# A change to a kernel

A Trainium2 kernel in raw Bass. Each change is traced through the code before it is run; then its result is given, and at the end why.

## The inputs

From the reference program:

~~~python
kernel_name = 'mk_adj_preln_d2_adj_r2_87eb56'
_drawn_inputs = setup_inputs
def setup_inputs(seed: int=0):
    np.random.seed(seed)
    _w = jnp.asarray
    def _rec_inputs():
        import jax
        import jax.numpy as jnp
        _gk = jax.random.key(seed)
        x = -9.806e-05 + 1 * jax.random.normal(jax.random.fold_in(_gk, 1), (4096, 64), jnp.float32)
        _a = jax.random.bernoulli(jax.random.fold_in(_gk, 2), 0.000488281, (4096, 4096))
        adj = _a.astype(jnp.int32)
        return (x, adj)
    x, adj = _rec_inputs()
    def _L0_gnn_setup():
        import jax, jax.numpy as jnp
        import numpy as np
        ALPHA = 0.2
        NEG_BIG = -9000000000000000.0
        key = jax.random.key(seed)
        k1, k2, k3, k4, k5 = jax.random.split(key, 5)
        N, M, F_in, F_out = (4096, 4096, 64, 64)
        item_embs = jax.random.normal(k1, (N, F_in), dtype=jnp.float32)
        entity_embs = jax.random.normal(k2, (M, F_in), dtype=jnp.float32)
        adj = jax.random.randint(k3, (N, M), 0, 2, dtype=jnp.int32)
        W = jax.random.normal(k4, (F_in, F_out), dtype=jnp.float32)
        a = jax.random.normal(k5, (2 * F_out, 1), dtype=jnp.float32)
        return {'item_embs': item_embs, 'entity_embs': entity_embs, 'adj': adj, 'W': W, 'a': a}
    _L0_gnn_all = _L0_gnn_setup()
    _L0_gnn_in = {k: v for k, v in _L0_gnn_all.items() if k in ('entity_embs', 'W', 'a')}
    del _L0_gnn_all
    def _L1_gnn_setup():
        import jax, jax.numpy as jnp
        import numpy as np
        ALPHA = 0.2
        NEG_INF = -9000000000000000.0
        key = jax.random.key(seed)
        k1, k2, k3, k4 = jax.random.split(key, 4)
        N, F_IN, F_OUT = (512, 64, 64)
        h = jax.random.normal(k1, (N, F_IN), dtype=jnp.float32)
        adj = jax.random.randint(k2, (N, N), 0, 2, dtype=jnp.int32)
        lim_W = 1.414 * np.sqrt(6.0 / (F_IN + F_OUT))
        W = jax.random.uniform(k3, (F_IN, F_OUT), minval=-lim_W, maxval=lim_W, dtype=jnp.float32)
        lim_a = 1.414 * np.sqrt(6.0 / (2 * F_OUT + 1))
        a = jax.random.uniform(k4, (2 * F_OUT, 1), minval=-lim_a, maxval=lim_a, dtype=jnp.float32)
        return {'h': h, 'adj': adj, 'W': W, 'a': a}
    _L1_gnn_all = _L1_gnn_setup()
    _L1_gnn_in = {k: v for k, v in _L1_gnn_all.items() if k in ('W', 'a')}
    del _L1_gnn_all
    return {'x': x, 'adj': adj, 'L0_gnn_entity_embs': _L0_gnn_in['entity_embs'], 'L0_gnn_W': _L0_gnn_in['W'], 'L0_gnn_a': _L0_gnn_in['a'], 'L1_gnn_W': _L1_gnn_in['W'], 'L1_gnn_a': _L1_gnn_in['a']}
def setup_inputs(seed=0):
    import zlib
    import numpy as np
    out = dict(_drawn_inputs(seed))
    spreads = {}
    factors = {}
    for name, (base, spread) in spreads.items():
        noise = np.random.default_rng([zlib.crc32(name.encode()), seed]).standard_normal(out[name].shape)
        drawn = base * np.exp(spread * noise) if base else spread * noise
        out[name] = jnp.asarray(drawn.astype(out[name].dtype))
    for name, factor in factors.items():
        out[name] = (out[name] * factor).astype(out[name].dtype)
    return out
~~~

## The kernel

This version passes the check below. Parts that the changes do not touch are left out, as marked.

~~~python
import concourse.bass as bass
from concourse import mybir
from contextlib import ExitStack
N = 4096
F = 64
P = 128
TILES = N // P
GT = 4
GROUPS = TILES // GT
ROWS = 13
CODES = -(-P // ROWS)
POS = CODES * P
POSBITS = 11
VALID = float(1 << POSBITS)
SEG = 64
NSEG = POS // SEG
TOP = 24
CH = 3
ENTRIES = CH * P
NCH = CH * GT
VF = F + 2
MROWS = CODES * ROWS
BIG = 1.0e30
FLOOR = -1.0e20
SLOPE = 0.2
EPS = 1e-5
NEWTON = 3
def const_columns():
    at, where = 0, {}
    for name, width in (("ident", P), ("code", CODES), ("before", P), ("tile", GT), ("block", 1),
                        ("slot", ENTRIES), ("entry", CH), ("top", TOP), ("group", CODES), ("bit", ROWS)):
        where[name] = (at, at + width)
        at += width
    return where, at
def graph_attention(nc, x, adj, ent, W0, a0, W1, a1, consts, places, tab0, tab1, out):
    fp32 = mybir.dt.float32
    bf16 = mybir.dt.bfloat16
    i32 = mybir.dt.int32
# ... lines 39 to 46 left out
    tab = [tab0, tab1]
    ctx = ExitStack()
    with ctx:
        def sb(name, shape, dt=fp32):
            return ctx.enter_context(nc.sbuf_tensor(name, shape, dt))
        def ps(name, shape):
            return ctx.enter_context(nc.psum_tensor(name, shape, fp32))
        def sem(name):
            return ctx.enter_context(nc.semaphore(name))
# ... lines 56 to 63 left out
        before = sb("before", [P, P], bf16)
        bit_w = sb("bit_w", [P, ROWS], i32)
# ... lines 66 to 72 left out
        W1e = sb("W1e", [F, VF])
# ... lines 74 to 79 left out
        V = [sb("V0", [P, TILES, VF]), sb("V1", [P, TILES, VF])]
        s = [sb("s0", [P, TILES]), sb("s1", [P, TILES])]
        sumV = [sb("sumV0", [P, F + 1]), sb("sumV1", [P, F + 1])]
        A = sb("A", [P, GT, N], i32)
# ... lines 84 to 95 left out
        R = sb("R", [P, ENTRIES])
        Xbd = sb("Xbd", [P, GT, TOP + 2])
        dist = sb("dist", [P, NCH])
        hit = sb("hit", [P, NCH, TOP])
        keyi = sb("keyi", [P, NCH], i32)
        grp = sb("grp", [P, NCH], i32)
        col = sb("col", [P, NCH], i32)
        code = sb("code", [P, NCH], i32)
        biti = sb("biti", [P, NCH, ROWS], i32)
        bitb = sb("bitb", [P, NCH, ROWS], bf16)
        grpb = sb("grpb", [P, NCH, CODES], bf16)
        mask = sb("mask", [P, NCH, MROWS], bf16)
# ... lines 108 to 115 stand in the diff
        E2 = sb("E2", [P, GT, ENTRIES])
        PT = sb("PT", [P, NCH, P])
        Mx = sb("Mx", [P, GT])
        Mc = sb("Mc", [P, GT])
        sM = sb("sM", [P, GT])
# ... lines 121 to 127 stand in the diff
        neg = sb("neg", [P, GT, F])
        en = sb("en", [P, GT, F])
        y = sb("y", [P, GT, F])
        outs = [sb("outa", [P, GT, F]), sb("outb", [P, GT, F])]
        sT = dist[:, 0:1]
# ... lines 133 to 142 left out
        work = ps("work", [P, 3, 512])
        kbank = ps("kbank", [P, 512])
        offs = low[:, 2, 400:401]
        entp = low[:, 2, 0:NCH * (TOP + 2)].rearrange("p (c g k) -> p c g k", c=CH, g=GT)
        nps = sums[:, 0:GT * (F + 1)].rearrange("p (t f) -> p t f", t=GT)
        whp = kbank[:, 0:GT * VF].rearrange("p (t f) -> p t f", t=GT)
# ... lines 149 to 157 left out
        keyps_ready = sem("keyps_ready")
        keys_copied = sem("keys_copied")
        keys_used = sem("keys_used")
        cnt_ready = sem("cnt_ready")
        offs_ready = sem("offs_ready")
# ... lines 163 to 169 stand in the diff
        sum_ready = sem("sum_ready")
        sum_copied = sem("sum_copied")
        tab_out = sem("tab_out")
        h1_ready = sem("h1_ready")
        h1t_ready = sem("h1t_ready")
        h1t_copied = sem("h1t_copied")
        wh_ready = sem("wh_ready")
        v1_copied = sem("v1_copied")
        row_done = sem("row_done")
        out_ready = sem("out_ready")
        stored = [sem("stored0"), sem("stored1")]
# ... lines 181 to 183 left out
        rows_in = [[sem(f"rows_in{L}{k}") for k in range(2)] for L in range(2)]
        def pair(name):
            return [sem(f"{name}_l0"), sem(f"{name}_l1")]
        wt_ready, wps_ready, bias_ready, exps_done = pair("wt_ready"), pair("wps_ready"), pair("bias_ready"), pair("exps_done")
        p_ready, pps_ready, pt_ready, nv_done = pair("p_ready"), pair("pps_ready"), pair("pt_ready"), pair("nv_done")
        neg_ready, elu_done = pair("neg_ready"), pair("elu_done")
# ... lines 190 to 193 left out
        def alone(eng):
            eng.sem_inc(passed, 1)
# ... lines 196 to 205 left out
        def bc(ap, axis, n):
            v = ap.unsqueeze(axis)
            shape = list(v.shape)
            shape[axis] = n
            return v.broadcast_to(shape)
        def at(buf, q, n=GT):
            if isinstance(q, int):
                return buf[:, q * n:(q + 1) * n]
            return buf[:, bass.ds(q * n, n)]
        def at3(buf, q, lo, hi, n=GT):
            if isinstance(q, int):
                return buf[:, q * n:(q + 1) * n, lo:hi]
            return buf[:, bass.ds(q * n, n), lo:hi]
        def positive(eng, semaphore, value):
            if not isinstance(value, int) or value > 0:
                eng.wait_ge(semaphore, value)
        def rolled(eng, first, last, body, peel):
            for v in range(first, first + peel):
                body(v, v % 2)
            mid = first + peel
            pairs = max(0, (min(last, GROUPS) - mid) // 2)
            assert mid % 2 == 0
            if pairs:
                with eng.Fori(mid // 2, mid // 2 + pairs) as i:
                    body(i * 2, 0)
# ... lines 231 to 238 stand in the diff
        block = block_ctx.enter_context(nc.Block())
        @block.sync
        def _(sp):
            sp.dma_start(cst[:, :], consts[:, :]).then_inc(in_small, 16)
            sp.dma_start(place_f[:, :], places[:, :]).then_inc(in_small, 16)
# ... lines 244 to 250 left out
            for k in range(GT):
                sp.dma_start(A[:, k, :], adj[k * P:(k + 1) * P, :]).then_inc(adj_in[k], 16)
                if k == 0:
                    sp.dma_start(xs[:, :, :], x_v).then_inc(in_x, 16)
            with sp.Fori(1, GROUPS) as q:
# ... lines 256 to 286 stand in the diff
                for c in range(CH):
                    last = nc.tensor.transpose(wps[:, t, c * P:(c + 1) * P], wT[:, c * GT + t, :], ident)
            last.then_inc(wps_ready[L], 1)
        def pe_probs(pe, L, q):
            pe.wait_ge(p_ready[L], q + 1)
            for t in range(GT):
# ... lines 293 to 303 stand in the diff
        def _(pe):
            pe.wait_ge(in_small, 128)
            pe.wait_ge(ready, 4)
            nc.tensor.transpose(sums[0:F, 0:F], W0s[:, :], ident[0:F, 0:F])
            nc.tensor.transpose(sums[0:F, F:2 * F], W1e[:, 0:F], ident[0:F, 0:F]).then_inc(pe_pre, 1)
# ... lines 309 to 313 left out
            for t in range(TILES):
                last = nc.tensor.matmul(kbank[:, 0:F + 1], ones[:, :], V[0][:, t, 0:F + 1],
                                        start=(t == 0), stop=(t == TILES - 1))
            last.then_inc(sum_ready, 1)
            pe.wait_ge(dve_pre, 2)
            pe.wait_ge(sum_copied, 1)
            def tile_codes(q, k):
                pe.wait_ge(edges_ready, q * GT + k + 1)
                positive(pe, codes_copied, q * GT + (k + 1 - 2))
                for b in range(TILES):
                    last = nc.tensor.matmul(low[:, k % 2, b * CODES:(b + 1) * CODES],
                                            edges[:, k % 2, b * P:(b + 1) * P], code_w[:, :], start=True, stop=True)
                last.then_inc(codes_done, 1)
            def offsets(q):
                pe.wait_ge(cnt_ready, q + 1)
                nc.tensor.matmul(offs, before[:, :], cntb[:, :], start=True, stop=True).then_inc(offs_ready, 1)
            def entry_list(q):
                pe.wait_ge(expand_ready, q + 1)
                for c in range(CH):
                    last = nc.tensor.matmul(entp[:, c, :, :], R[:, c * P:(c + 1) * P], Xbd[:, :, :],
                                            start=True, stop=True)
# ... lines 335 to 342 stand in the diff
                    nc.tensor.matmul(kbank[:, 0:m * P], ones2[:, :], place_w[:, g0 * P:(g0 + m) * P],
                                     start=True, stop=False)
                    for g in range(m):
                        last = nc.tensor.matmul(kbank[:, g * P:(g + 1) * P],
                                                codes[:, g0 + g, :, :].rearrange("p a b -> p (a b)"), ident,
                                                start=False, stop=(g == m - 1))
                    last.then_inc(keyps_ready, 1)
            def hidden_t(q):
                pe.wait_ge(h1_ready, q + 1)
                alone(pe)
                for t in range(GT):
                    last = nc.tensor.transpose(sums[0:F, t * P:(t + 1) * P], h1[:, t, :], ident)
# ... lines 355 to 389 stand in the diff
                                        start=(t == 0), stop=(t == TILES - 1))
            last.then_inc(sum_ready, 1)
            pe.wait_ge(over_ready, 1)
# ... lines 393 to 406 stand in the diff
                nc.scalar.activation(E1[:, t, :], wps[:, t, :], ACT.Exp, bias=bias1[:, t:t + 1])
                last = nc.scalar.activation(E2[:, t, :], wps[:, t, :], ACT.Exp, bias=bias2[:, t:t + 1], scale=SLOPE)
            last.then_inc(exps_done[L], 1)
        def act_probs(act, L, q):
            act.wait_ge(pps_ready[L], q + 1)
            positive(act, nv_done[L], q)
            for c in range(CH):
                last = nc.scalar.copy(PT[:, c * GT:(c + 1) * GT, :],
                                      pps[L][:, c, :].rearrange("p (t r) -> p t r", t=GT))
            last.then_inc(pt_ready[L], 1)
        def act_elu(act, L, q):
            act.wait_ge(neg_ready[L], q + 1)
            nc.scalar.activation(en[:, :, :], neg[:, :, :], ACT.Exp).then_inc(elu_done[L], 1)
        @block.scalar
        def _(act):
# ... lines 422 to 425 left out
            def copy_codes(q, k):
                act.wait_ge(codes_done, q * GT + k + 1)
                if k == 0:
                    positive(act, keyps_ready, q * 3)
                nc.scalar.copy(codes[:, :, k, :],
                               low[:, k % 2, 0:TILES * CODES].rearrange("p (b c) -> p c b", c=CODES)
                               ).then_inc(codes_copied, 1)
            def copy_keys(q):
                for n, g0 in enumerate(range(0, CODES, 4)):
                    m = min(4, CODES - g0)
                    act.wait_ge(keyps_ready, q * 3 + (n + 1))
                    if n == 0:
                        positive(act, keys_used, q)
                    nc.scalar.copy(keys[:, g0 * P:(g0 + m) * P], kbank[:, 0:m * P]).then_inc(keys_copied, 1)
            def copy_hidden(q):
                act.wait_ge(h1t_ready, q + 1)
                nc.scalar.copy(h1T[:, :, :], sums[0:F, :].rearrange("p (t r) -> p t r", t=GT)).then_inc(h1t_copied, 1)
            def copy_values(q):
                act.wait_ge(wh_ready, q + 1)
                nc.scalar.copy(at3(V[1], q, 0, F), whp[:, :, 0:F])
                nc.scalar.copy(at(s[1], q), whp[:, :, F])
                nc.scalar.copy(at3(V[1], q, F + 1, F + 2), whp[:, :, F + 1:F + 2]).then_inc(v1_copied, 1)
                act.wait_ge(v1_copied, q + 1)
                if isinstance(q, int):
                    dst = tab_v[1][:, q * GT:(q + 1) * GT, :]
                else:
                    dst = tab_v[1][:, bass.ds(q * GT, GT), :]
                act.dma_start(dst, at3(V[1], q, 0, VF)).then_inc(tab_out, 16)
# ... lines 454 to 491 stand in the diff
        def layernorm_relu(dve, link, src, dst, t, xc, sq, n):
            alone(dve)
            link(nc.vector.reduce_sum(t["sum"][:, :], src, X))
            link(nc.vector.tensor_scalar(t["nmean"][:, :], t["sum"][:, :], -1.0 / F, None, ALU.mult))
            link(nc.vector.tensor_tensor(xc, src, bc(t["nmean"][:, :], 2, F), ALU.add))
            link(nc.vector.tensor_tensor(sq, xc, xc, ALU.mult))
            link(nc.vector.reduce_sum(t["ssq"][:, :], sq, X))
            link(nc.vector.tensor_scalar(t["var"][:, :], t["ssq"][:, :], 1.0 / F, EPS, ALU.mult, ALU.add))
            r, v = t["rstd"][:, :], t["var"][:, :]
            ri, g = r.bitcast(i32), t["ssq"][:, :]
            link(nc.vector.tensor_scalar(ri, v.bitcast(i32), 1, None, ALU.logical_shift_right))
            link(nc.vector.tensor_scalar(ri, ri, -1.0, float(0x5F3759DF), ALU.mult, ALU.add))
            for _ in range(NEWTON):
                link(nc.vector.tensor_tensor(g, r, r, ALU.mult))
                link(nc.vector.scalar_tensor_tensor(g, g, -0.5, v, ALU.mult, ALU.mult))
# ... lines 507 to 536 stand in the diff
            link(last)
# ... lines 538 to 547 stand in the diff
            dve.wait_ge(elu_done[L], q + 1)
            link(nc.vector.scalar_tensor_tensor(y[:, :, :], hp[:, :, :], 0.0, at(xs if L == 0 else x1, q),
                                                ALU.max, ALU.add))
            if L == 0:
                xq = at(x1, q)
                link(nc.vector.scalar_tensor_tensor(xq, en[:, :, :], -1.0, y[:, :, :], ALU.add, ALU.add))
                layernorm_relu(dve, link, xq, h1[:, :, :], ln, lnc[:, :, :], lnq[:, :, :], GT).then_inc(h1_ready, 1)
            else:
                if not isinstance(q, int) or q >= 2:
                    dve.wait_ge(stored[k], (q - k) * 8)
                nc.vector.scalar_tensor_tensor(outs[k][:, :, :], en[:, :, :], -1.0, y[:, :, :],
                                               ALU.add, ALU.add).then_inc(out_ready, 1)
            link.check()
        @block.vector
        def _(dve):
# ... lines 563 to 566 left out
            nc.vector.tensor_copy(before[:, :], cst[:, where["before"][0]:where["before"][1]])
# ... lines 568 to 570 left out
            nc.vector.tensor_copy(a0b[:, :, :], a0s[:, :].unsqueeze(2).broadcast_to([F, 2, P]))
# ... lines 572 to 580 left out
            link(nc.vector.tensor_tensor(lnc0, V[0][:, :, 0:F], bc(wbc[:, 1, :], 1, TILES), ALU.mult))
# ... lines 582 to 584 left out
            link(nc.vector.tensor_tensor(lnc0, h0[:, :, :], bc(wbc[:, 0, :], 1, TILES), ALU.mult))
            link(nc.vector.reduce_sum(s[0][:, :], lnc0, X))
            def tile_edges(q, k):
                dve.wait_ge(adj_in[k], (q + 1) * 16)
                positive(dve, codes_done, q * GT + (k + 1 - 2))
                nc.vector.tensor_scalar(edges[:, k % 2, :], A[:, k, :], 0.0, None, ALU.is_gt).then_inc(edges_ready, 1)
            def best_keys(q):
                link = linker(dve, link_b1, q, LINKS_B1)
                dve.wait_ge(keys_copied, q * 3 + 3)
                alone(dve)
                for n in range(NSEG):
                    last = nc.vector.max(slots[:, n, :], keys[:, n * SEG:(n + 1) * SEG])
                last.then_inc(keys_used, 1)
# ... lines 598 to 600 left out
                for r in range(TOP // 8):
                    alone(dve)
                    link(nc.vector.max(top[:, 8 * r:8 * r + 8], flat))
                    if r < TOP // 8 - 1:
                        alone(dve)
# ... lines 606 to 610 left out
                link(nc.vector.tensor_tensor(kept[:, 0:TOP], top[:, :], isv[:, :], ALU.mult))
                nc.vector.tensor_copy(cntb[:, :], cnt[:, :]).then_inc(cnt_ready, 1)
                link.check()
            def expand(q):
# ... lines 615 to 619 left out
                link(nc.vector.tensor_scalar(over[:, 3:4], end[:, :], float(ENTRIES), 2.0 * VALID, ALU.is_gt, ALU.mult))
                link(nc.vector.tensor_tensor(over[:, 0:1], over[:, 0:1], over[:, 3:4], ALU.max))
                nc.vector.tensor_tensor(Xbd[:, :, :], bc(kept[:, :], 1, GT), bc(tile_of, 2, TOP + 2), ALU.mult)
                nc.vector.scalar_tensor_tensor(R[:, :], slot_no, end[:, 0:1], R0[:, :],
                                               ALU.is_lt, ALU.mult).then_inc(expand_ready, 1)
                link.check()
            def decode(q):
# ... lines 627 to 629 left out
                link(nc.vector.tensor_tensor(d3, bc(entry_no, 2, GT), entp[:, :, :, TOP], ALU.subtract))
                link(nc.vector.tensor_tensor(hit[:, :, :], bc(top_no, 1, NCH), bc(dist[:, :], 2, TOP), ALU.is_equal))
                e3 = entp.rearrange("p c g k -> p (c g) k")
                link(nc.vector.tensor_tensor(hit[:, :, :], hit[:, :, :], e3[:, :, 0:TOP], ALU.mult))
# ... lines 634 to 638 left out
                link(nc.vector.tensor_tensor(biti[:, :, :], bc(code[:, :], 2, ROWS), bc(bit_w[:, :], 1, NCH),
                                             ALU.bitwise_and))
                nc.vector.scalar_tensor_tensor(at(idx_all, q, NCH), e3[:, :, TOP + 1], float(P), col[:, :],
                                               ALU.mult, ALU.add).then_inc(idx_ready, 1)
                link(nc.vector.tensor_scalar(bitb[:, :, :], biti[:, :, :], 0.0, None, ALU.is_gt))
                link(nc.vector.tensor_tensor(grpb[:, :, :], bc(group_no, 1, NCH), bc(grp[:, :], 2, CODES),
                                             ALU.is_equal))
                m4 = mask[:, :, :].rearrange("p n (c r) -> p n c r", c=CODES)
                link(nc.vector.tensor_tensor(m4, bc(grpb[:, :, :], 3, ROWS), bc(bitb[:, :, :], 2, CODES), ALU.mult))
                pq = pen[:, q, :, :] if isinstance(q, int) else pen[:, bass.ds(q, 1), :, :].rearrange("p a b c -> p (a b) c")
# ... lines 649 to 679 stand in the diff
            link(nc.vector.reduce_max(end[0:1, :], sums[0:1, 384:512], X))
# ... lines 681 to 699 stand in the diff
        score = A[:, 1, :].bitcast(fp32)
        ex1 = A[:, 2, :].bitcast(fp32)
        ex2 = A[:, 3, :].bitcast(fp32)
        trow = edges[:, :, :].rearrange("p a b -> p (a b)").bitcast(fp32)
        diag = wT[:, 0, :]
        UNITS = TILES // 4
        g = {n: sem("g_" + n) for n in (
            "x_in", "adj_in", "score_ready", "diag_ready", "spread", "spread_copied", "sum_ready", "sum_copied",
            "bias_ready", "exps_done", "p_ready", "turned", "turned_copied", "values_done", "neg_ready",
            "elu_done", "h1_ready", "h1t_ready", "h1t_copied", "wh_ready", "v1_copied", "out_ready", "stored")}
        g_link = {n: sem("g_link_" + n) for n in ("a0", "a1", "b0", "b1", "c0", "c1")}
        def one(buf, t):
            return buf[:, t:t + 1] if isinstance(t, int) else buf[:, bass.ds(t, 1)]
        def one3(buf, t, lo, hi):
            return buf[:, t:t + 1, lo:hi] if isinstance(t, int) else buf[:, bass.ds(t, 1), lo:hi]
# ... lines 715 to 723 left out
        def _(sp):
            def program():
                sp.dma_start(xs[:, :, :], x_v).then_inc(g["x_in"], 16)
                for L in range(2):
                    def tile(t):
                        if L or not isinstance(t, int):
                            sp.wait_ge(g["score_ready"], L * TILES + t)
                        sp.dma_start(A[:, 0, :], adj[bass.ds(t * P, P), :]).then_inc(g["adj_in"], 16)
# ... lines 732 to 734 left out
        def _(pe):
            def program():
                for L in range(2):
                    if L:
                        pe.wait_ge(g["v1_copied"], TILES)
                        for t in range(TILES):
                            last = nc.tensor.matmul(kbank[:, 0:F + 1], ones[:, :], V[1][:, t, 0:F + 1],
                                                    start=(t == 0), stop=(t == TILES - 1))
                        last.then_inc(g["sum_ready"], 1)
# ... lines 744 to 748 left out
                    def turn(t, u):
                        if u == 0:
                            pe.wait_ge(g["p_ready"], L * TILES + t + 1)
                        if L or u or not isinstance(t, int):
                            if not (L == 0 and isinstance(t, int) and u < 2):
                                pe.wait_ge(g["turned_copied"], (L * TILES + t) * UNITS + (u - 1))
                        for b in range(4):
                            last = nc.tensor.transpose(work[:, u % 2, b * P:(b + 1) * P],
                                                       ex1[:, (4 * u + b) * P:(4 * u + b + 1) * P], ident)
                        last.then_inc(g["turned"], 1)
                    def values(t, u):
                        pe.wait_ge(g["turned_copied"], (L * TILES + t) * UNITS + (u + 1))
                        for b in range(4):
                            last = nc.tensor.matmul(nps[:, 0, :], PT[:, 4 * (u % 2) + b, :], V[L][:, 4 * u + b, 0:F + 1],
                                                    start=(u + b == 0), stop=(4 * u + b == TILES - 1))
                        last.then_inc(g["values_done"], 1)
                    def tile(t):
# ... lines 766 to 770 left out
                        if L == 0:
                            pe.wait_ge(g["h1_ready"], t + 1)
                            alone(pe)
# ... lines 774 to 780 left out
        def _(act):
            def program():
                for L in range(2):
# ... lines 784 to 786 left out
                    def spread(t):
                        act.wait_ge(g["spread"], L * TILES + t + 1)
                        nc.scalar.copy(trow[:, t * P:(t + 1) * P] if isinstance(t, int) else trow[:, bass.ds(t * P, P)],
                                       kbank[:, 0:P]).then_inc(g["spread_copied"], 1)
                    each_tile(act, spread)
                    def tile(t):
                        act.wait_ge(g["bias_ready"], L * TILES + t + 1)
                        nc.scalar.activation(ex1, score, ACT.Exp, bias=bias1[:, 0:1])
                        nc.scalar.activation(ex2, score, ACT.Exp, bias=bias2[:, 0:1], scale=SLOPE
                                             ).then_inc(g["exps_done"], 1)
                        for u in range(UNITS):
                            act.wait_ge(g["turned"], (L * TILES + t) * UNITS + (u + 1))
                            if not (L == 0 and isinstance(t, int) and u < 2):
                                act.wait_ge(g["values_done"], (L * TILES + t) * UNITS + (u - 1))
                            nc.scalar.copy(PT[:, 4 * (u % 2):4 * (u % 2) + 4, :],
                                           work[:, u % 2, :].rearrange("p (b r) -> p b r", b=4)
                                           ).then_inc(g["turned_copied"], 1)
                        act.wait_ge(g["neg_ready"], L * TILES + t + 1)
                        nc.scalar.activation(en[:, 0, :], neg[:, 0, :], ACT.Exp).then_inc(g["elu_done"], 1)
                        if L == 0:
# ... lines 807 to 809 left out
                            nc.scalar.copy(one3(V[1], t, 0, F), whp[:, 0:1, 0:F])
                            nc.scalar.copy(one(s[1], t), whp[:, 0, F:F + 1])
                            nc.scalar.copy(one3(V[1], t, F + 1, F + 2), whp[:, 0:1, F + 1:F + 2]
                                           ).then_inc(g["v1_copied"], 1)
                        else:
                            act.wait_ge(g["out_ready"], t + 1)
                            act.dma_start(out[bass.ds(t * P, P), :], outs[0][:, 0, :]).then_inc(g["stored"], 16)
                    each_tile(act, tile, 1)
                act.wait_ge(g["stored"], 16 * TILES)
            general(act, program)
        @block.vector
        def _(dve):
            def program():
                dve.wait_ge(g["x_in"], 16)
                for L in range(2):
                    if L:
                        dve.wait_ge(g["v1_copied"], TILES)
                    def spread(t):
                        if L or not isinstance(t, int):
                            dve.wait_ge(g["spread_copied"], L * TILES + t)
                        nc.vector.tensor_scalar(diag, ident, one3(V[L], t, F + 1, F + 2).rearrange("p a b -> p (a b)"),
                                                None, ALU.mult).then_inc(g["diag_ready"], 1)
                    each_tile(dve, spread, 1)
                    dve.wait_ge(g["spread_copied"], (L + 1) * TILES)
                    def tile(t):
                        link = linker(dve, g_link[f"a{L}"], t, 7)
                        dve.wait_ge(g["adj_in"], (L * TILES + t + 1) * 16)
                        nc.vector.tensor_scalar(score, A[:, 0, :], 0.0, -BIG, ALU.is_le, ALU.mult
                                                ).then_inc(g["score_ready"], 1)
                        dve.wait_ge(g["score_ready"], L * TILES + t + 1)
# ... lines 840 to 852 stand in the diff
                        link(nc.vector.scalar_tensor_tensor(y[:, 0:1, :], hp[:, 0:1, :], 0.0, one3(xs, t, 0, F),
                                                            ALU.max, ALU.add))
                        if L == 0:
                            link(nc.vector.scalar_tensor_tensor(one3(xs, t, 0, F), en[:, 0:1, :], -1.0, y[:, 0:1, :],
                                                                ALU.add, ALU.add))
                            layernorm_relu(dve, link, one3(xs, t, 0, F), h1[:, 0:1, :], {k: v[:, 0:1] for k, v in ln.items()},
                                           lnc[:, 0:1, :], lnq[:, 0:1, :], 1).then_inc(g["h1_ready"], 1)
                        else:
                            if not isinstance(t, int):
                                dve.wait_ge(g["stored"], t * 16)
                            nc.vector.scalar_tensor_tensor(outs[0][:, 0:1, :], en[:, 0:1, :], -1.0, y[:, 0:1, :],
                                                           ALU.add, ALU.add).then_inc(g["out_ready"], 1)
# ... lines 865 to 890 left out
def kernel(**inputs):
# ... lines 892 to 905 left out
    for n in range(2):
        args.append(nc.dram_tensor(f"value_table{n}", (N, VF), _mybir.dt.float32, kind="Internal").ap())
# ... lines 908 to 913 left out
~~~

## The check

Each version is built for the chip and then run in the instruction-level simulator with its race detector on. The run must end, and the outputs must be finite and agree with the reference within bounds. A version can fail by a data race, a semaphore race, a deadlock, NaN or inf, wrong values, a read of memory that it has not written, or a refusal by the build. The simulator fills memory that was never written with NaN and refuses most reads of bytes that still belong to an earlier tile.

## Change 1, to the kernel above

~~~diff
--- before.py
+++ after.py
@@ -108,8 +108,9 @@
         R0 = mask[:, :, :].rearrange("p n m -> p (n m)").bitcast(fp32)[:, 0:ENTRIES]
         pen = sb("pen", [P, GROUPS, NCH, MROWS], bf16)
         idx_all = sb("idx_all", [P, GROUPS * NCH], i32)
-        idx = [sb("idxa", [P, NCH], i32), sb("idxb", [P, NCH], i32)]
         flag = sb("flag", [1, 1], i32)
+        Vrows1 = A[:, 0:2, :].rearrange("p k n -> p (k n)").bitcast(fp32)[:, 0:GROUPS * NCH * VF].rearrange(
+            "p (q c v) -> p q c v", q=GROUPS, c=NCH)
         Vg = [sb("Vga", [P, NCH, VF]), sb("Vgb", [P, NCH, VF])]
         wT = sb("wT", [P, NCH, P])
         E1 = sb("E1", [P, GT, ENTRIES])
@@ -121,7 +122,7 @@
         guard = sb("guard", [P, GT])
         bias1 = sb("bias1", [P, GT])
         bias2 = sb("bias2", [P, GT])
-        empty = sb("empty", [P, GT])
+        empty = sb("empty", [P, 2, GT])
         att = sb("att", [P, GT, F + 1])
         rden = sb("rden", [P, GT])
         hp = sb("hp", [P, GT, F])
@@ -163,7 +164,6 @@
         expand_ready = sem("expand_ready")
         entries_ready = sem("entries_ready")
         idx_ready = sem("idx_ready")
-        idx_copied = sem("idx_copied")
         ready = sem("const_ready")
         pe_pre = sem("pe_pre")
         dve_pre = sem("dve_pre")
@@ -231,8 +231,12 @@
                     body(i * 2 + 1, 1)
             for v in range(mid + 2 * pairs, last):
                 body(v, v % 2)
-        LAG_B, LAG_T = 1, 2
-        STEPS = GROUPS + LAG_T
+        def rows1(q):
+            if isinstance(q, int):
+                return Vrows1[:, q, :, :]
+            return Vrows1[:, bass.ds(q, 1), :, :].rearrange("p a c v -> p (a c) v")
+        LAG_B, LAG_T, LAG_R = 1, 2, 3
+        STEPS = GROUPS + LAG_R
         def has(v, lag):
             return not isinstance(v, int) or 0 <= v - lag < GROUPS
         block_ctx = ExitStack()
@@ -256,31 +260,29 @@
                 for k in range(GT):
                     sp.wait_ge(edges_ready, q * GT + (k + 1 - GT))
                     sp.dma_start(A[:, k, :], adj[bass.ds(q * (GT * P) + k * P, P), :]).then_inc(adj_in[k], 16)
+        def gather(L, q, rows):
+            for c in range(NCH):
+                nc.gpsimd.indirect_dma_start(
+                    out=rows[:, c, :], out_offset=None, in_=tab[L][:, :],
+                    in_offset=bass.IndirectOffsetOnAxis(ap=idx_all[:, q * NCH + c:q * NCH + c + 1], axis=0),
+                ).then_inc(rows_in[L][q % 2], 16)
         @block.gpsimd
         def _(pool):
             nc.gpsimd.memset(ones[:, :], 1.0).then_inc(ready, 1)
             nc.gpsimd.memset(ones2[:, :], 1.0).then_inc(ready, 1)
             nc.gpsimd.memset(V[0][:, :, F:F + 1], 1.0).then_inc(ready, 1)
             nc.gpsimd.memset(V[1][:, :, F:F + 1], 1.0).then_inc(ready, 1)
-            def gather(L, q, k):
-                if L == 0:
-                    pool.wait_ge(idx_ready, q + 1)
-                positive(pool, nv_done[L], q - 1)
-                if L == 1:
-                    if not isinstance(q, int) or q >= 2:
-                        pool.wait_ge(rows_in[1][k], (q - k) * (NCH * 8))
-                nc.gpsimd.tensor_copy(idx[k][:, :], at(idx_all, q, NCH)).then_inc(idx_copied, 1)
-                pool.wait_ge(idx_copied, L * GROUPS + q + 1)
-                alone(pool)
-                for c in range(NCH):
-                    nc.gpsimd.indirect_dma_start(
-                        out=Vg[k][:, c, :], out_offset=None, in_=tab[L][:, :],
-                        in_offset=bass.IndirectOffsetOnAxis(ap=idx[k][:, c:c + 1], axis=0),
-                    ).then_inc(rows_in[L][k], 16)
             pool.wait_ge(tab_out, 16)
-            rolled(pool, 0, GROUPS, lambda q, k: gather(0, q, k), 2)
+            for q in range(GROUPS):
+                pool.wait_ge(idx_ready, q + 1)
+                if q >= 2:
+                    pool.wait_ge(nv_done[0], q - 1)
+                gather(0, q, Vg[q % 2])
             pool.wait_ge(tab_out, 16 * (1 + GROUPS))
-            rolled(pool, 0, GROUPS, lambda q, k: gather(1, q, k), 2)
+            for q in range(GROUPS):
+                if q >= 2:
+                    pool.wait_ge(rows_in[1][q % 2], (q // 2) * NCH * 16)
+                gather(1, q, rows1(q))
         def pe_scores(pe, L, q):
             pe.wait_ge(wt_ready[L], q + 1)
             for t in range(GT):
@@ -293,11 +295,11 @@
                 for c in range(CH):
                     last = nc.tensor.transpose(pps[L][:, c, t * P:(t + 1) * P], E1[:, t, c * P:(c + 1) * P], ident)
             last.then_inc(pps_ready[L], 1)
-        def pe_values(pe, L, q, k):
+        def pe_values(pe, L, q, rows):
             pe.wait_ge(pt_ready[L], q + 1)
             for t in range(GT):
                 for c in range(CH):
-                    last = nc.tensor.matmul(nps[:, t, :], PT[:, c * GT + t, :], Vg[k][:, c * GT + t, 0:F + 1],
+                    last = nc.tensor.matmul(nps[:, t, :], PT[:, c * GT + t, :], rows[:, c * GT + t, 0:F + 1],
                                             start=(c == 0), stop=(c == CH - 1))
             last.then_inc(nv_done[L], 1)
         @block.tensor
@@ -335,8 +337,8 @@
                 last.then_inc(entries_ready, 1)
             def key_pieces(q):
                 pe.wait_ge(codes_copied, (q + 1) * GT)
-                if not isinstance(q, int) or q >= 2:
-                    pe.wait_ge(v1_copied, q - 1)
+                if not isinstance(q, int) or q >= 3:
+                    pe.wait_ge(v1_copied, q - 2)
                 for n, g0 in enumerate(range(0, CODES, 4)):
                     m = min(4, CODES - g0)
                     positive(pe, keys_copied, q * 3 + n)
@@ -355,35 +357,32 @@
                 last.then_inc(h1t_ready, 1)
             def hidden_w(q):
                 pe.wait_ge(h1t_copied, q + 1)
-                pe.wait_ge(keys_copied, min(3 * (q + 2), 3 * GROUPS) if isinstance(q, int) else 3 * (q + 2))
+                pe.wait_ge(keys_copied, min(3 * (q + 3), 3 * GROUPS) if isinstance(q, int) else 3 * (q + 3))
                 for t in range(GT):
                     last = nc.tensor.matmul(whp[:, t, :], h1T[:, t, :], W1e[:, :], start=True, stop=True)
                 last.then_inc(wh_ready, 1)
             def step(v, k):
+                if has(v, 0):
+                    tile_codes(v, 0)
+                    tile_codes(v, 1)
+                if has(v, LAG_B):
+                    offsets(v - LAG_B)
                 if has(v, LAG_T):
                     pe_scores(pe, 0, v - LAG_T)
                 if has(v, 0):
-                    tile_codes(v, 0)
-                if has(v, LAG_B):
-                    offsets(v - LAG_B)
-                if has(v, 0):
-                    tile_codes(v, 1)
+                    tile_codes(v, 2)
+                if has(v, LAG_R):
+                    hidden_t(v - LAG_R)
+                    hidden_w(v - LAG_R)
                 if has(v, LAG_B):
                     entry_list(v - LAG_B)
+                if has(v, 0):
+                    tile_codes(v, 3)
+                    key_pieces(v)
                 if has(v, LAG_T):
                     pe_probs(pe, 0, v - LAG_T)
-                if has(v, 0):
-                    tile_codes(v, 2)
-                if has(v, LAG_T):
-                    pe_values(pe, 0, v - LAG_T, k)
-                if has(v, 0):
-                    tile_codes(v, 3)
-                if has(v, LAG_T):
-                    hidden_t(v - LAG_T)
-                    hidden_w(v - LAG_T)
-                if has(v, 0):
-                    key_pieces(v)
-            rolled(pe, 0, STEPS, step, 2)
+                    pe_values(pe, 0, v - LAG_T, Vg[k])
+            rolled(pe, 0, STEPS, step, 4)
             pe.wait_ge(v1_copied, GROUPS)
             for t in range(TILES):
                 last = nc.tensor.matmul(kbank[:, 0:F + 1], ones[:, :], V[1][:, t, 0:F + 1],
@@ -393,14 +392,13 @@
             nc.tensor.matmul(sums[0:1, 384:512], over[:, 1:2], ident, start=True, stop=True).then_inc(overT_ready, 1)
             pe.wait_ge(flag_ready, 1)
             def step1(v, k):
-                if isinstance(v, int) and v >= GROUPS:
-                    pe_values(pe, 1, v - 1, 1 - k)
-                    return
-                pe_scores(pe, 1, v)
-                if not isinstance(v, int) or v >= 1:
-                    pe_values(pe, 1, v - 1, 1 - k)
-                pe_probs(pe, 1, v)
-            rolled(pe, 0, GROUPS + 1, step1, 2)
+                if has(v, 0):
+                    positive(pe, exps_done[1], v)
+                    pe_scores(pe, 1, v)
+                if has(v, 1):
+                    pe_probs(pe, 1, v - 1)
+                    pe_values(pe, 1, v - 1, rows1(v - 1))
+            rolled(pe, 0, GROUPS + 2, step1, 2)
         def act_exps(act, L, q):
             act.wait_ge(bias_ready[L], q + 1)
             for t in range(GT):
@@ -454,38 +452,37 @@
             def step(v, k):
                 if has(v, 0):
                     copy_codes(v, 0)
+                    copy_codes(v, 1)
+                if has(v, LAG_R):
+                    act_elu(act, 0, v - LAG_R)
+                if has(v, 0):
+                    copy_codes(v, 2)
+                if has(v, LAG_R):
+                    copy_hidden(v - LAG_R)
+                    copy_values(v - LAG_R)
                 if has(v, LAG_T):
                     act_exps(act, 0, v - LAG_T)
                 if has(v, 0):
-                    copy_codes(v, 1)
+                    copy_codes(v, 3)
+                    copy_keys(v)
                 if has(v, LAG_T):
                     act_probs(act, 0, v - LAG_T)
-                if has(v, 0):
-                    copy_codes(v, 2)
-                if has(v, LAG_T):
-                    act_elu(act, 0, v - LAG_T)
-                if has(v, 0):
-                    copy_codes(v, 3)
-                if has(v, LAG_T):
-                    copy_hidden(v - LAG_T)
-                    copy_values(v - LAG_T)
-                if has(v, 0):
-                    copy_keys(v)
-            rolled(act, 0, STEPS, step, 2)
+            rolled(act, 0, STEPS, step, 4)
             act.wait_ge(sum_ready, 2)
             nc.scalar.copy(sumV[1][:, :], kbank[:, 0:F + 1]).then_inc(sum_copied, 1)
             def step1(v, k):
-                if not isinstance(v, int) or v >= 1:
-                    act_elu(act, 1, v - 1)
-                if not isinstance(v, int) or v < GROUPS:
+                if has(v, 2):
+                    act_elu(act, 1, v - 2)
+                if has(v, 1):
+                    act_probs(act, 1, v - 1)
+                if has(v, 0):
                     act_exps(act, 1, v)
-                    act_probs(act, 1, v)
-                if not isinstance(v, int) or v >= 1:
-                    act.wait_ge(out_ready, v)
-                    q = v - 1
+                if has(v, 2):
+                    q = v - 2
+                    act.wait_ge(out_ready, q + 1)
                     dst = out_v[:, q * GT:(q + 1) * GT, :] if isinstance(q, int) else out_v[:, bass.ds(q * GT, GT), :]
-                    act.dma_start(dst, outs[1 - k][:, :, :]).then_inc(stored[1 - k], 16)
-            rolled(act, 0, GROUPS + 1, step1, 2)
+                    act.dma_start(dst, outs[k][:, :, :]).then_inc(stored[k], 16)
+            rolled(act, 0, GROUPS + 2, step1, 2)
             for k in range(2):
                 act.wait_ge(stored[k], 16 * (GROUPS // 2))
         LINKS_B1, LINKS_B2, LINKS_B3, LINKS_T2, LINKS_T4A, LINKS_T4B = 10, 3, 11, 5, 4, (11 + 3 * NEWTON, 1)
@@ -507,30 +504,30 @@
                 link(nc.vector.scalar_tensor_tensor(r, g, 1.5, r, ALU.add, ALU.mult))
             link(nc.vector.tensor_scalar(xc, xc, 0.0, None, ALU.max))
             return nc.vector.tensor_tensor(dst, xc, bc(t["rstd"][:, :], 2, F), ALU.mult)
-        def biases(link, L, q, sAP, n):
+        def biases(link, L, q, k, sAP, n):
             link(nc.vector.tensor_scalar(Mc[:, 0:n], Mx[:, 0:n], FLOOR, None, ALU.max))
-            nc.vector.tensor_scalar(empty[:, 0:n], Mx[:, 0:n], FLOOR, None, ALU.is_lt)
+            nc.vector.tensor_scalar(empty[:, k, 0:n], Mx[:, 0:n], FLOOR, None, ALU.is_lt)
             link(nc.vector.tensor_tensor(sM[:, 0:n], Mc[:, 0:n], sAP, ALU.add))
             link(nc.vector.scalar_tensor_tensor(guard[:, 0:n], sM[:, 0:n], SLOPE, sM[:, 0:n], ALU.mult, ALU.max))
             link(nc.vector.tensor_tensor(bias1[:, 0:n], sAP, guard[:, 0:n], ALU.subtract))
             return nc.vector.scalar_tensor_tensor(bias2[:, 0:n], sAP, SLOPE, guard[:, 0:n], ALU.mult, ALU.subtract)
-        def dve_masked(dve, L, q, k):
+        def dve_masked(dve, L, q, k, rows):
             dve.wait_ge(rows_in[L][k], (q - k + 2) * (NCH * 8))
             pq = pen[:, q, :, 0:P] if isinstance(q, int) else pen[:, bass.ds(q, 1), :, 0:P].rearrange("p a b c -> p (a b) c")
-            nc.vector.tensor_tensor(wT[:, :, :], pq, Vg[k][:, :, F + 1:F + 2].broadcast_to([P, NCH, P]),
+            nc.vector.tensor_tensor(wT[:, :, :], pq, rows[:, :, F + 1:F + 2].broadcast_to([P, NCH, P]),
                                     ALU.add).then_inc(wt_ready[L], 1)
-        def dve_guards(dve, L, q):
+        def dve_guards(dve, L, q, k):
             link = linker(dve, link_t2[L], q, LINKS_T2)
             dve.wait_ge(wps_ready[L], q + 1)
             link(nc.vector.reduce_max(Mx[:, :], wps, X))
-            biases(link, L, q, at(s[L], q), GT).then_inc(bias_ready[L], 1)
+            biases(link, L, q, k, at(s[L], q), GT).then_inc(bias_ready[L], 1)
             link.check()
         def dve_weights(dve, L, q):
             dve.wait_ge(exps_done[L], q + 1)
             nc.vector.tensor_tensor(E1[:, :, :], E1[:, :, :], E2[:, :, :], ALU.max).then_inc(p_ready[L], 1)
-        def attended(link, L, q, n, npsAP, tiles):
+        def attended(link, L, q, k, n, npsAP, tiles):
             link(nc.vector.tensor_tensor(att[:, 0:n, :], bc(sumV[L][:, :], 1, n),
-                                         bc(empty[:, 0:n], 2, F + 1), ALU.mult))
+                                         bc(empty[:, k, 0:n], 2, F + 1), ALU.mult))
             link(nc.vector.tensor_tensor(att[:, 0:n, :], att[:, 0:n, :], npsAP, ALU.add))
             link(nc.vector.reciprocal(rden[:, 0:n], att[:, 0:n, F]))
             last = nc.vector.tensor_tensor(hp[:, 0:n, :], att[:, 0:n, 0:F], bc(rden[:, 0:n], 2, F), ALU.mult)
@@ -538,10 +535,10 @@
             if L == 0:
                 link(nc.vector.tensor_tensor(hp[:, 0:n, :], hp[:, 0:n, :], tiles(h0), ALU.add))
             return nc.vector.tensor_scalar(neg[:, 0:n, :], hp[:, 0:n, :], 0.0, None, ALU.min)
-        def dve_attended(dve, L, q):
+        def dve_attended(dve, L, q, k):
             link = linker(dve, link_t4a[L], q, LINKS_T4A + (L == 0))
             dve.wait_ge(nv_done[L], q + 1)
-            attended(link, L, q, GT, nps, lambda b: at(b, q)).then_inc(neg_ready[L], 1)
+            attended(link, L, q, k, GT, nps, lambda b: at(b, q)).then_inc(neg_ready[L], 1)
             link.check()
         def dve_rows(dve, L, q, k):
             link = linker(dve, link_t4b[L], q, LINKS_T4B[L])
@@ -649,31 +646,30 @@
                 link(nc.vector.tensor_scalar(pq, mask[:, :, :], BIG, -BIG, ALU.mult, ALU.add))
                 link.check()
             def step(v, k):
-                if has(v, LAG_T):
-                    dve_masked(dve, 0, v - LAG_T, k)
                 if has(v, 0):
                     tile_edges(v, 0)
+                    tile_edges(v, 1)
                 if has(v, LAG_B):
                     best_keys(v - LAG_B)
+                if has(v, LAG_R):
+                    dve_attended(dve, 0, v - LAG_R, 1 - k)
                 if has(v, LAG_T):
-                    dve_guards(dve, 0, v - LAG_T)
-                if has(v, 0):
-                    tile_edges(v, 1)
+                    dve_masked(dve, 0, v - LAG_T, k, Vg[k])
+                if has(v, 0):
+                    tile_edges(v, 2)
+                if has(v, LAG_R):
+                    dve_rows(dve, 0, v - LAG_R, 1 - k)
                 if has(v, LAG_B):
                     expand(v - LAG_B)
                 if has(v, LAG_T):
-                    dve_weights(dve, 0, v - LAG_T)
-                if has(v, 0):
-                    tile_edges(v, 2)
+                    dve_guards(dve, 0, v - LAG_T, k)
+                if has(v, 0):
+                    tile_edges(v, 3)
                 if has(v, LAG_B):
                     decode(v - LAG_B)
                 if has(v, LAG_T):
-                    dve_attended(dve, 0, v - LAG_T)
-                if has(v, 0):
-                    tile_edges(v, 3)
-                if has(v, LAG_T):
-                    dve_rows(dve, 0, v - LAG_T, k)
-            rolled(dve, 0, STEPS, step, 2)
+                    dve_weights(dve, 0, v - LAG_T)
+            rolled(dve, 0, STEPS, step, 4)
             nc.vector.tensor_copy(over[:, 1:2], over[:, 0:1]).then_inc(over_ready, 1)
             link = linker(dve, link_end)
             dve.wait_ge(overT_ready, 1)
@@ -681,19 +677,17 @@
             nc.vector.tensor_scalar(flag[:, :], end[0:1, :], VALID, None, ALU.is_ge).then_inc(flag_ready, 1)
             dve.wait_ge(sum_copied, 2)
             def step1(v, k):
-                run = not isinstance(v, int) or v < GROUPS
-                fin = not isinstance(v, int) or v >= 1
-                if run:
-                    dve_masked(dve, 1, v, k)
-                if fin:
-                    dve_attended(dve, 1, v - 1)
-                if run:
-                    dve_guards(dve, 1, v)
-                if fin:
-                    dve_rows(dve, 1, v - 1, 1 - k)
-                if run:
-                    dve_weights(dve, 1, v)
-            rolled(dve, 0, GROUPS + 1, step1, 2)
+                if has(v, 2):
+                    dve_attended(dve, 1, v - 2, k)
+                if has(v, 0):
+                    dve_masked(dve, 1, v, k, rows1(v))
+                if has(v, 2):
+                    dve_rows(dve, 1, v - 2, k)
+                if has(v, 1):
+                    dve_weights(dve, 1, v - 1)
+                if has(v, 0):
+                    dve_guards(dve, 1, v, k)
+            rolled(dve, 0, GROUPS + 2, step1, 2)
         block_ctx.close()
         block_ctx = ExitStack()
         block = block_ctx.enter_context(nc.Block())
@@ -840,13 +834,13 @@
                         link(nc.vector.tensor_tensor(score, score, trow, ALU.add))
                         link(nc.vector.reduce_max(Mx[:, 0:1], score, X))
                         link(nc.vector.tensor_copy(sT, one(s[L], t)))
-                        biases(link, L, t, sT, 1).then_inc(g["bias_ready"], 1)
+                        biases(link, L, t, 0, sT, 1).then_inc(g["bias_ready"], 1)
                         link.check()
                         dve.wait_ge(g["exps_done"], L * TILES + t + 1)
                         nc.vector.tensor_tensor(ex1, ex1, ex2, ALU.max).then_inc(g["p_ready"], 1)
                         link = linker(dve, g_link[f"b{L}"], t, LINKS_T4A + (L == 0))
                         dve.wait_ge(g["values_done"], (L * TILES + t + 1) * UNITS)
-                        attended(link, L, t, 1, nps[:, 0:1, :], lambda b: one3(b, t, 0, F)).then_inc(g["neg_ready"], 1)
+                        attended(link, L, t, 0, 1, nps[:, 0:1, :], lambda b: one3(b, t, 0, F)).then_inc(g["neg_ready"], 1)
                         link.check()
                         link = linker(dve, g_link[f"c{L}"], t, LINKS_T4B[L])
                         dve.wait_ge(g["elu_done"], L * TILES + t + 1)
~~~

### Trace

1. Hunks in order:
- `idx` is dropped. `Vrows1` is a view of `A[:, 0:2, :]`. `empty` becomes [P, 2, GT]. `idx_copied` is dropped.
- `rows1` and `LAG_R` = 3 are added, so STEPS = 11.
- The Pool queue is unrolled and gathers straight from `idx_all`, into `Vg` for layer 0 and `Vrows1` for layer 1.
- `pe_values` takes `rows`. The `kbank` waits shift by one group. PE steps are reordered and peel is 4. Layer 1 gets GROUPS + 2 steps.
- ACT and DVE steps are reordered the same way. `biases` and `attended` take a parity.

2. Sizes. GROUPS = 8, NCH = 12, VF = 66, so 8·12·66 = 6336 fp32. `A[:, 0:2, :]` holds 8192 words, so the view fits. In `rows1`, merging (a c) with a = 1 is regular. SBUF shrinks by 96 bytes and grows by 16.

3. Can the layer 1 gathers overwrite live adjacency? Pool waits `tab_out` at 16·9 = 144, so all eight value stores have landed. The last follows `v1_copied` 8, which follows `h1_ready` 8 on DVE, after every `tile_edges` read of A. Each A load was awaited through `adj_in`. The bytes are free, and the later block's use of A comes after this block closes.

4. Pool semaphores. Layer 0 at q=2 waits `nv_done[0]` >= 1, so values(0) has read `Vg[0]`; q=7 waits 6, so values(5) has read `Vg[1]`. DVE's read of the same buffer precedes those values. Layer 1: q=2 waits `rows_in[1][0]` >= 192, q=4 waits 384, q=7 waits `rows_in[1][1]` >= 576. The Trainium skill's DMA section warns that two in-flight DMAs sharing a semaphore can satisfy a wait early. Here the same-parity predecessor has fully counted, and DVE waits for all 12 DMAs of its group (192, 384, ...). The dropped `nv_done[1]` wait guarded buffer reuse, and each layer 1 group now has its own region.

5. Index reads. `idx_ready` >= q+1 covers the DVE write of that slice of `idx_all`, each slice is written once, and layer 1 starts later still. The `alone(pool)` before the gathers is gone. The visible body only increments `passed`; why it stands in some places is not printed, and no data order in the shown lines depends on it.

6. Rolled loops. Layer 0: v = 0..3 peeled, (min(11,8)−4)//2 = 2 pairs cover 4..7, then 8, 9, 10. Layer 1: 0, 1 peeled, three pairs cover 2..7, then 8, 9. A dynamic v has every lag in range: v−3 is at least 1, and layer 1's v−2 at least 0. Parities: `Vg[k]` for v−2, `1 - k` for v−3, k for layer 1's v−2. All match q%2.

7. `kbank`. At PE step 3, `hidden_w(0)` waits `keys_copied` 9, covering groups 0..2, then `key_pieces(3)` waits `v1_copied` 1. At step 7, `hidden_w(4)` waits 21 and the pieces wait `v1_copied` 5. At steps 8 to 10 the cap gives 24. No piece and hidden product overlap.

8. `sums`. At step 5, `hidden_t(2)` waits `h1_ready` 3, after DVE has read nps of group 2. `hidden_w(2)` waits `h1t_copied`, so ACT has read `sums` before values(3) writes it. At step 9, hidden(6) precedes values(7); at step 10, hidden(7) follows DVE's read.
In layer 1, values(v−1) follows scores(v), whose `wt_ready` v+1 comes after attended(v−2). At v=8 there are no scores; `pe_probs(7)` waits `p_ready` 8, from a DVE step that starts with attended(6). That closes the last trip too.

9. `work`. Layer 0: probs(q) waits `p_ready`, which follows `exps_done`; the next scores follow `pt_ready` on PE. Layer 1 issues scores(v) before probs(v−1), and the new `positive(pe, exps_done[1], v)` guards wps. Would probs(v−1) land on fresh scores? The definition of `pps` is left out; it is indexed by layer, and no printed line puts layer 1's view on `work`. Its own reuse is covered by `pt_ready` of v−2.

10. SBUF between engines. wT: masked(q) follows the earlier guards, which waited `wps_ready`. E1 in layer 1: ACT runs `act_probs(v-1)`, which waits `pps_ready`, before `act_exps(v)`. bias1 and bias2: `dve_weights(v-1)` waits `exps_done` v before guards(v). PT: `positive(act, nv_done[L], q)` remains. `empty`: guards(v−1) now precedes attended(v−2), and the two parities keep them apart.

11. h1. Could rows(v−3) overwrite h1 while hidden_t(v−4) reads it? At v=5, `tile_edges(5, 2)` waits `codes_done` 21, produced by PE after step 4's `hidden_t(1)`. At v=8 no edge tile exists, but attended(5) waited `nv_done` 6, and values(5) follows `hidden_t(4)` in PE step 7. Steps 9 and 10 follow the same chain. PE matmuls complete in program order, as the Trainium skill states for TensorE, so h1 is covered.

12. Deadlock, layer 0, v=5. DVE emits edges 0 and 1; PE does codes 0 and 1; ACT copies them, then waits neg of group 2. DVE best_keys(4) uses the previous step's copies, and attended(2) uses values(2) from PE step 4. DVE masked(3) releases PE scores(3). DVE edges 2 needs `codes_done` 21, already met. ACT elu(2) releases rows(2), then PE hidden_t(2); ACT has copy_codes 2 fed by PE before that. expand(4) feeds entry_list(4); guards(3) feeds exps(3); edges 3 and decode(4) follow. Key pieces and copies alternate, then weights(3), probs, copy, values. There is no cycle. Gather(3) needs idx of step 4 and `nv_done` 2.

13. Deadlock, layer 1, v=4. attended(2) needs values(2) from PE step 3; masked(4) releases scores(4), with `exps_done` 4 from ACT step 3. elu(2) releases rows(2), weights(3) releases probs(3), and ACT copies for values(3). guards(4) releases exps(4). rows(2) waits `stored[0]` 16, from the output DMA issued in ACT step 2. This closes too. v=9 only finishes group 7, and each `stored` reaches 64.

14. Scratch across DVE's new order. rows(v−3) now falls between best_keys and expand, while `kept` and `cnt` are live. Where `lnc`, `lnq` and the `ln` members live is left out, so overlap cannot be read; no printed line shows one. R, Xbd and cntb are still released by the `entries_ready` and `offs_ready` pairs.

15. Weighing. No fault is established. The riskiest new access is layer 1's gather into `A`, closed by `pool.wait_ge(tab_out, 16 * (1 + GROUPS))`. After it comes the early scores write, closed by the `exps_done[1]` wait. Remaining doubt lies in unseen aliases of `pps` and the layernorm scratch. The expected result is a pass.

Verdict before the run: it passes the check (chance of passing: 80 in 100).

### Result

The version passed the check.

## Why change 1 passed

A near version failed with a data race:

~~~text
PsumBankConflict: PSUM bank conflict (core 0): PE WRITE(work) and the earlier Activation READ(work) both use PSUM bank 4, partitions 0-31, and nothing orders them: the earlier instruction is Activation instruction #199 and engine PE is only synchronized with Activation instructions through #195.
Prior Instruction I-2774 : ACT Activation out=[dt.float32@E2_set+384:[[1536, 128], [1, 384]]] in=[dt.float32@work_set+384:[[1536, 128], [1, 384]], dt.float32@bias2_set+1:[[4, 128], [1, 1]], 0.2, 0] func=ActivationFunctionType.Exp 
[cut]
~~~

From that version to this one:

~~~diff
--- before.py
+++ after.py
@@ -394,4 +394,5 @@
             def step1(v, k):
                 if has(v, 0):
+                    positive(pe, exps_done[1], v)
                     pe_scores(pe, 1, v)
                 if has(v, 1):
~~~

The place most easily broken is `wps` in `work`. In layer 1 PE now issues `pe_scores(pe, 1, v)` before `pe_probs(pe, 1, v - 1)`.

The other wait before those writes is `wt_ready[L]` at v + 1. DVE's `dve_masked` of step v comes after `dve_weights` of step v−1, which waited only `exps_done` v−1, so groups 0 to v−2. The exponentials of group v−1 may still be reading `wps`. `positive(pe, exps_done[1], v)` covers exactly group v−1: at v=1 it waits 1, at v=7 it waits 7.

The near version differs only by lacking that line. Its message names a PE write of `work` against I-2774, an `ACT.Exp` into `E2` at +384 with `bias2` at +1, so t=1, with PE synchronized only through #195 and the read at #199. That this is a layer 1 trip is likely; the message names no layer.

In the earlier kernel `pe_probs(pe, 1, v)` waited `p_ready`, which follows `exps_done`, before the next scores.

The rule is in the message and the PSUM page: two engines on one bank and quadrant must be ordered. On trn2 the PSUM page calls the overlap a hardware error that can spoil reads.

The trace in hindsight. Step 9 decided it: "the new `positive(pe, exps_done[1], v)` guards wps", though it did not show that `wt_ready` alone reaches only group v−2. Step 15 put the gather into `A` ahead of this write; the near run failed at the write. Steps 5, 9 and 14 touch left-out lines: the reach of `alone`, the bank of `pps`, and the place of the layernorm scratch. The pass settles these only for the check, on this schedule.

To carry over. When a software pipeline moves a PSUM write ahead of an instruction whose wait used to protect the bank, work out which group each remaining wait covers, and look for one that covers the last reader.
